# A change to a kernel

A Trainium2 kernel in raw Bass. Each change is traced through the code before it is run; then its result is given, and at the end why.

## The inputs

The reference program's inputs, by name, type and shape:

~~~text
L0_attn_x: float32 [16, 512, 128]
L0_attn_norm1_w: float32 [128]
L0_attn_in_proj_w: float32 [548, 128]
L0_attn_conv_w: float32 [288, 4]
L0_attn_conv_b: float32 [288]
L0_attn_A_log: float32 [4, 16]
L0_attn_dt_bias: float32 [4]
L0_attn_D: float32 [4]
L0_attn_out_proj_w: float32 [128, 256]
L0_attn_norm2_w: float32 [128]
L0_attn_gate_w: float32 [352, 128]
L0_attn_up_w: float32 [352, 128]
L0_attn_down_w: float32 [128, 352]
L0_ffn_weight_q: int8 [128, 128]
L0_ffn_weight_scale: float32 [128]
L0_ffn_bias: float32 [128]
~~~

## The kernel

This version passes the check below. Parts that the changes do not touch are left out, as marked.

~~~python
from contextlib import ExitStack
import numpy as np
import concourse.bass as bass
from concourse import mybir
ALU = mybir.AluOpType
ACT = mybir.ActivationFunctionType
AX = mybir.AxisListType
F32 = mybir.dt.float32
BF16 = mybir.dt.bfloat16
I8 = mybir.dt.int8
I32 = mybir.dt.int32
P = 128
NB, SEQ = 16, 512
BP = 2
PAIRS = NB // BP
T = BP * SEQ
NT = T // P
CB = SEQ // P
NH, DH, NS = 4, 64, 16
DI = NH * DH
NF = 352
FT = [128, 128, 96]
SUB = 32
NSUB = P // SUB
TAPS = 4
BCW = T // 4
LANES_IN = 16 * 2 * BP
ROUND = 1.5 * 2.0 ** 23
TWO_PI = 6.283185
BIG = 1e35
SEM_DMA = 16
C_CW, C_CB, C_BCW, C_BCB, C_D, C_DTB, C_ALOG, C_N1, C_N2 = 0, 8, 10, 14, 15, 17, 18, 19, 20
N_COLS = 21
R_ID, R_ONES, R_MASK, R_ALOG, R_WS, R_BIAS, R_SEL = 0, 1, 2, 3, 4, 5, 6
N_ROWS = 7
HL = P // BP
MID, OWN, NR = 4, 20, 24
def reused(engine, sem, n):
    if not (isinstance(n, int) and n == 0):
        engine.wait_ge(sem, n)
def build(nc, x, w_in, w_rep, w_gu, w_out, w_down, w_q, cols, rows, out):
    x_t = x.rearrange("b (c p) d -> (b c) p d", p=P)
    out_t = out.rearrange("b (c p) d -> (b c) p d", p=P)
    with ExitStack() as ctx:
        def sb(name, shape, dt=F32):
            return ctx.enter_context(nc.sbuf_tensor(name, shape, dt))
        def ps(name, shape, dt=F32):
            return ctx.enter_context(nc.psum_tensor(name, shape, dt))
        def sems(names):
            return [ctx.enter_context(nc.semaphore(n)) for n in names.split()]
        win = sb("win", [P, 2 * DI + 2 * NS])
        wrep = sb("wrep", [P, HL])
        wgu = sb("wgu", [P, 2, NF])
        wo = sb("wo", [P, 2, P])
        wd = sb("wd", [P, 3, P])
        wq8 = sb("wq8", [P, P // 4], I32)
        wq = sb("wq", [P, P], BF16)
        col = sb("col", [P, N_COLS])
        row = sb("row", [P, N_ROWS, P])
        identb = sb("identb", [P, P], BF16)
        selc = sb("selc", [P, HL])
        omega = sb("omega", [P, 1])
        ones = sb("ones", [P, SEQ])
        tiny = sb("tiny", [P, 1])
        quarter = sb("quarter", [P, 1])
        nquarter = sb("nquarter", [P, 1])
        mhalf = sb("mhalf", [P, NT])
        eps = sb("eps", [P, 2, NT])
        turn = sb("turn", [P, 1])
        part = sb("part", [P, 3, NT])
        xa = sb("xa", [P, NT, P])
        xf = sb("xf", [P, NT, P])
        xnx = sb("xnx", [P, 3, NT, P + 1])
# ... lines 74 to 81 left out
        hst = sb("hst", [P, 2, NT])
        xrT = sb("xrT", [P, 2, BP, SEQ + TAPS - 1])
        xqT = sb("xqT", [P, 2, T], BF16)
        u = sb("u", [P, 2, 2, T])
# ... lines 86 to 116 left out
        hnT = sb("hnT", [P, T])
        sg = sb("sg", [P, T])
        ff = sb("ff", [P, 3, T])
        g = sb("g", [P, NT, P])
        res = sb("res", [P, NT, P])
        W0 = ps("W0", [P, T])
        W1 = ps("W1", [P, T])
        W2 = ps("W2", [P, T])
        X = ps("X", [P, SEQ])
        Xc = X[:, 0:DH * (CB - 1)].rearrange("p (d j) -> p d j", j=CB - 1)
        Y = ps("Y", [P, SEQ])
# ... lines 128 to 130 left out
         stats, halves, joined, mean_var, rstd_t, rstd, r1_t, r1, xn_ready, shift, amax, xscale, rxs, xr_ready, xs_t, xq_ready) = sems(
            "first_in later_in xa_in xf_in out_done pool_set scaled_first scaled_later alog_set ones_set act_set "
            "stats halves joined mean_var rstd_t rstd r1_t r1 xn_ready shift amax xscale rxs xr_ready xs_t xq_ready")
        (xrT_mm, xrT_ready, xqT_mm, xqT_ready, dt_mm, u_mm, bc_mm, ss_mm, z_mm, rep_mm, uT_mm,
         u_tap, u_conv, u_ready, bc_tap, bc_conv, bc_silu, bc_sq, ss_ln, bcn_ready,
         sz_ready, uT_ready) = sems(
            "xrT_mm xrT_ready xqT_mm xqT_ready dt_mm u_mm bc_mm ss_mm z_mm rep_mm uT_mm "
            "u_tap u_conv u_ready bc_tap bc_conv bc_silu bc_sq ss_ln bcn_ready "
            "sz_ready uT_ready")
        (sp_min, sp_exp, sp_ln, dt_ready, x2, lg_ready, sr_steps, atan_in, atan, turns,
         th_ready, th_round, frac, sin_ready, fabs, cos_ready, big_ready, own_diff, block_diff,
         own_exp, rx_ready, rt_in, rho_ready, k_dt, k_b, k_parts, q_c, q_parts, kc_in, qf_in,
         ncos_ready, qd_ready, qa_ready, qc_ready, q0_ready, ke_ready) = sems(
            "sp_min sp_exp sp_ln dt_ready x2 lg_ready sr_steps atan_in atan turns "
            "th_ready th_round frac sin_ready fabs cos_ready big_ready own_diff block_diff "
            "own_exp rx_ready rt_in rho_ready k_dt k_b k_parts q_c q_parts kc_in qf_in "
            "ncos_ready qd_ready qa_ready qc_ready q0_ready ke_ready")
        (keT_mm, keT_ready, g_mm, gs_ready, within_mm, ku_mm, state, o_mm, skip_added, yg_ready, out_mm, h_ready,
         h_sq, h_rstd, hn_ready, hnT_mm, hnT_ready, gu_mm, gsilu, ff_ready, down_mm,
         gq_mm, g_scaled, g_wscaled, g_bias, g_ready, s_ready, sg_done, part_ready, res_ready) = sems(
            "keT_mm keT_ready g_mm gs_ready within_mm ku_mm state o_mm skip_added yg_ready out_mm h_ready "
            "h_sq h_rstd hn_ready hnT_mm hnT_ready gu_mm gsilu ff_ready down_mm "
            "gq_mm g_scaled g_wscaled g_bias g_ready s_ready sg_done part_ready res_ready")
        ident = row[:, R_ID, :]
        first_loads = [(col[:], cols), (row[:, 0:R_SEL], rows[:, 0:R_SEL]), (win[:], w_in), (wrep[:], w_rep), (wq8[:], w_q)]
        later_loads = [(row[:, R_SEL:], rows[:, R_SEL:]), (wgu[:], w_gu), (wo[:], w_out), (wd[:], w_down)]
        FIRST = SEM_DMA * len(first_loads)
        LATER = SEM_DMA * len(later_loads)
        POOL_SET_FIRST = 13
        def c(k, n=1):
            return col[:, k:k + n]
        qc = qcb[:, :, 0:NSUB * P].rearrange("p c (i t) -> p c i t", t=P)
        q_own = qcb[:].rearrange("p c (i t) -> p c i t", t=P + SUB)[:, :, :, 0:SUB]
        def xn_of(m):
            return xnx[:, m % 3, :, 0:P]
        def g_of(k):
            return xa if k == PAIRS - 1 else g
        gate_place = (W1[:, 0:SEQ], W1[:, SEQ:T], W0[:, SEQ:T])
        up_place = (W2[:, 0:SEQ], W2[:, SEQ:T], X[:])
        block = ctx.enter_context(nc.Block())
        def stages(stage):
            for k in range(-1, PAIRS):
                stage(k, k % 2)
        def has_cur(k):
            return not isinstance(k, int) or k >= 0
        def has_next(k):
            return not isinstance(k, int) or k + 1 < PAIRS
        def has_norm(k):
            return not isinstance(k, int) or k + 2 < PAIRS
        def has_load(k):
            return not isinstance(k, int) or k + 3 < PAIRS
        def chunks(a):
            return a.rearrange("p (c t) -> p c t", t=P) if len(a.shape) == 2 else a.rearrange("p b (c t) -> p (b c) t", t=P)
        @block.sync
        def _(sp_):
            def tokens(t, q, first=0, n=NT):
                return t[bass.ds(q * NT + first, n)].rearrange("c p d -> p c d")
            sp_.dma_start(xa[:], tokens(x_t, 0)).then_inc(xa_in, SEM_DMA)
            for to, frm in first_loads:
                sp_.dma_start(to, frm).then_inc(first_in, SEM_DMA)
            for to, frm in later_loads:
                sp_.dma_start(to, frm).then_inc(later_in, SEM_DMA)
            def load_x(m):
                sp_.wait_ge(xn_ready, NT * m)
                sp_.dma_start(xa[:], tokens(x_t, m)).then_inc(xa_in, SEM_DMA)
            load_x(1)
            def lanes(to, frm, part, sem):
                for phase in range(2):
                    for b in range(BP):
                        sp_.dma_start(to[phase::2, CB * b:CB * b + CB], part(frm[HL * b:HL * b + HL], phase)).then_inc(sem, SEM_DMA)
            def stage(k, par):
                n = k + 1
                if has_cur(k):
                    reused(sp_, res_ready, 2 * k)
                    sp_.dma_start(xf[:], tokens(x_t, k)).then_inc(xf_in, SEM_DMA)
                if has_next(k):
                    sp_.wait_ge(rx_ready, n + 1)
                    lanes(rt, rx, lambda a, phase: a, rt_in)
                    if has_cur(k) and has_load(k):
                        load_x(k + 3)
                    sp_.wait_ge(k_parts, n + 1)
                    lanes(kc, kk, lambda a, phase: a[:, 1 - phase].rearrange("p (c t) -> p c t", t=P), kc_in)
                    sp_.wait_ge(q_parts, n + 1)
                    lanes(qf, qq, lambda a, phase: a[:, phase].rearrange("p (c t) -> p c t", t=P), qf_in)
                    if not has_cur(k):
                        load_x(k + 3)
                if has_cur(k):
                    for b in range(BP):
                        if not has_next(k) and b:
                            for i in range(2):
                                sp_.wait_ge(res_ready, 2 * k + 2 + i)
                                c0 = CB + i * CB // 2
                                sp_.dma_start(tokens(out_t, k, c0, CB // 2), res[:, c0:c0 + CB // 2]).then_inc(out_done, SEM_DMA)
                            continue
                        sp_.wait_ge(res_ready, 2 * k + b + 1)
                        sp_.dma_start(tokens(out_t, k, CB * b, CB), res[:, CB * b:CB * b + CB]).then_inc(out_done, SEM_DMA)
            stages(stage)
            sp_.wait_ge(out_done, SEM_DMA * (BP * PAIRS + 1))
        @block.gpsimd
        def _(pool):
            TT = nc.gpsimd.tensor_tensor
            nc.gpsimd.memset(mhalf[:], -0.5).then_inc(pool_set, 1)
            nc.gpsimd.memset(eps[:, 0, :], 1e-5).then_inc(pool_set, 1)
            nc.gpsimd.memset(eps[:, 1, :], 1e-6).then_inc(pool_set, 1)
            nc.gpsimd.memset(xnx[:, :, :, P:], float(np.sqrt(P * 1e-6))).then_inc(pool_set, 1)
            nc.gpsimd.memset(lgx[:, :, 0:1], 0.0).then_inc(pool_set, 1)
            for i, v in enumerate((-0.5, 1.0 / P, 0.25)):
# ... lines 238 to 278 left out
            def factors_of_h(k, b):
                js = slice(CB * b, CB * b + CB)
                pool.wait_ge(h_sq, NT * k + CB * b + CB)
                TT(hst[:, 1, js], hst[:, 0, js], mhalf[:, js], ALU.pow).then_inc(h_rstd, 1)
            def scale_and_bias(k):
                gk = g_of(k)
# ... lines 285 to 288 left out
            def last_stage(k):
                for b in range(BP):
                    cc = slice(CB * b, CB * b + CB)
                    factors_of_h(k, b)
                    pool.wait_ge(g_ready, k + 1)
                    pool.wait_ge(xf_in, SEM_DMA * (k + 1))
                    pool.wait_ge(out_done, SEM_DMA * BP * k)
                    if b == 0:
                        pool.wait_ge(yg_ready, 4 * k + 4)
                    else:
                        pool.wait_ge(hn_ready, 2 * k + 2)
                    TT(res[:, cc], xa[:, cc], xn_of(k)[:, cc], ALU.mult).then_inc(sg_done, 1)
                    pool.wait_ge(sg_done, 2 * k + b + 1)
                    TT(res[:, cc], res[:, cc], xf[:, cc], ALU.add).then_inc(part_ready, 1)
# ... lines 303 to 373 left out
        def _(pe):
            mm, transpose = nc.tensor.matmul, nc.tensor.transpose
            def project_sequence(W, w, par, b):
                return mm(W[:, SEQ * b:SEQ * b + SEQ], w, xrT[:, par, b, TAPS - 1:], start=True, stop=True)
            def project(W, w, par, sem):
                for b in range(BP):
                    i_ = project_sequence(W, w, par, b)
                i_.then_inc(sem, 1)
            def spread_bc(W, sel, which):
                for j in range(4):
                    b, half = divmod(j, 2)
# ... lines 385 to 395 left out
            def front_bc(m, par):
                pe.wait_ge(xrT_ready, 2 * m + 2)
                for j in range(4):
                    b, t0 = divmod(BCW * j, SEQ)
                    i_ = mm(Y[32 * j:32 * j + 32, 0:BCW + TAPS - 1], win[:, 2 * DI:2 * DI + 2 * NS],
                            xrT[:, par, b, t0:t0 + BCW + TAPS - 1], start=True, stop=True)
                i_.then_inc(bc_mm, 1)
            def front_dt(m, par):
                for b in range(BP):
                    i_ = mm(X[HL * b:HL * b + HL, :], wrep[:], xrT[:, par, b, TAPS - 1:], start=True, stop=True)
                i_.then_inc(dt_mm, 1)
            def u_to_tokens(half, n, par, W):
                for j in range(CB):
                    for c_ in range(2):
                        t0 = (half * CB + j) * P
                        i_ = transpose(W[:, DI * j + P * c_:DI * j + P * c_ + P], u[:, par, c_, t0:t0 + P], ident)
                i_.then_inc(uT_mm, 1)
            def keys_to_tokens(k, b):
                for j in range(CB - 1):
                    i_ = transpose(Y[:, P * j:P * j + P], ke[:, CB * b + j, :], ident)
                i_.then_inc(keT_mm, 1)
            def scores(k, b, c_):
                W = (W1, W2)[c_]
                last = [None, None]
                for j in range(CB):
                    for i in range(NSUB):
                        s0 = SUB * i
                        for e in range(2):
                            r = slice(32 * (2 * c_ + e), 32 * (2 * c_ + e) + 32)
                            last[e] = mm(W[s0:s0 + SUB, SEQ * e + P * j + s0:SEQ * e + P * j + P],
                                         kc[r, CB * b + j, s0:s0 + SUB], qc[r, CB * b + j, i, s0:], start=True, stop=True)
                last[0].then_inc(g_mm, 1)
                last[1].then_inc(g_mm, 1)
# ... lines 429 to 438 left out
            def outputs_within(k, b, c_):
# ... lines 440 to 442 left out
                for j in range(CB):
                    for e in range(2):
                        hh = 2 * c_ + e
                        i_ = mm(W0[DH * e:DH * e + DH, SEQ * c_ + P * j:SEQ * c_ + P * j + P],
                                uT[:, CB * b + j, DH * hh:DH * hh + DH], gs[:, hh, P * j:P * j + P], start=(j == 0),
                                stop=(j == 0), skip_group_check=True)
                i_.then_inc(within_mm, 1)
            def outputs_from_state(k, b):
                pe.wait_ge(q0_ready, k + 1)
                pe.wait_ge(state, 2 * k + b + 1)
                for j in range(1, CB):
                    for e in range(2):
                        for c_ in range(2):
                            r = slice(32 * (2 * c_ + e), 32 * (2 * c_ + e) + 32)
                            i_ = mm(W0[DH * e:DH * e + DH, SEQ * c_ + P * j:SEQ * c_ + P * j + P], sbd[r, :, j - 1],
                                    q0[r, CB * b + j, :], start=False, stop=True, skip_group_check=True)
                i_.then_inc(o_mm, 2)
            def output_projection(k, par, b):
                W = (Y, W0)[b]
                for j in range(CB):
                    for c_ in range(2):
                        i_ = mm(W[:, P * j:P * j + P], u[:, par, c_, SEQ * b + P * j:SEQ * b + P * j + P], wo[:, c_, :],
                                start=(c_ == 0), stop=(c_ == 1))
                i_.then_inc(out_mm, 1)
            def quantised_branch(k, par, b, W=Y):
                if b and W is Y and has_next(k):
                    pe.wait_ge(g_scaled, NT * k + CB)
                for j in range(CB):
                    i_ = mm(W[:, P * j:P * j + P], xqT[:, par, SEQ * b + P * j:SEQ * b + P * j + P], wq[:],
                            start=True, stop=True)
                i_.then_inc(gq_mm, 1)
            def gate_up_sequence(k, W, which, f, b):
                w = FT[f]
                return mm(W[0:w, SEQ * b:SEQ * b + SEQ], wgu[:, which, P * f:P * f + w], hnT[:, SEQ * b:SEQ * b + SEQ],
                          start=True, stop=True)
            def gate_up(k, W, which, f):
                for b in range(BP):
                    if which == 0 and f == 0:
                        pe.wait_ge(hnT_ready, 2 * k + b + 1)
                    i_ = gate_up_sequence(k, W, which, f, b)
                i_.then_inc(gu_mm, 1)
            def normalised_to_features(k, W, b):
                pe.wait_ge(hn_ready, 2 * k + b + 1)
                for j in range(CB):
                    i_ = transpose(W[:, P * j:P * j + P], hn[:, CB * b + j, :], ident)
                i_.then_inc(hnT_mm, 1)
            def down(k, b):
                for j in range(CB * b, CB * b + CB):
                    for f in range(3):
                        w = FT[f]
                        i_ = mm(W0[:, P * j:P * j + P], ff[0:w, f, P * j:P * j + P], wd[0:w, f, :],
                                start=(f == 0), stop=(f == 2))
                i_.then_inc(down_mm, 1)
            def last_stage(k, par):
                pe.wait_ge(uT_ready, 2 * k + 2)
                scores(k, 0, 1)
                pe.wait_ge(g_scaled, NT * k + CB)
                state_terms(k, 0)
                pe.wait_ge(s_ready, 2 * k)
                outputs_within(k, 0, 0)
                outputs_within(k, 0, 1)
                outputs_from_state(k, 0)
                scores(k, 1, 0)
                pe.wait_ge(keT_ready, 2 * k + 1)
                pe.wait_ge(g_scaled, NT * (k + 1))
                keys_to_tokens(k, 1)
                scores(k, 1, 1)
                state_terms(k, 1)
                pe.wait_ge(yg_ready, 4 * k + 2)
                output_projection(k, par, 0)
                outputs_within(k, 1, 0)
                outputs_within(k, 1, 1)
                outputs_from_state(k, 1)
                pe.wait_ge(state, 2 * k + 2)
                keep_busy(X[:], 1)
                normalised_to_features(k, X[:], 0)
                pe.wait_ge(hnT_ready, 2 * k + 1)
                pe.wait_ge(gs_ready, NH * (2 * k + 2))
                def half(W, which, f, b):
                    i_ = mm(W[0:FT[f], :], wgu[:, which, P * f:P * f + FT[f]], hnT[:, SEQ * b:SEQ * b + SEQ], start=True, stop=True)
                    i_.then_inc(gu_mm, 1)
                def gate_half(f, b):
                    if b:
                        pe.wait_ge(gsilu, 3 * k + f + 1)
                    half(gate_place[f], 0, f, b)
                def up_half(f, b):
                    if b:
                        pe.wait_ge(ff_ready, 3 * k + f + 1)
                    half(up_place[f], 1, f, b)
                gate_half(0, 0)
                up_half(0, 0)
                pe.wait_ge(yg_ready, 4 * k + 4)
                output_projection(k, par, 1)
                gate_half(1, 0)
                up_half(1, 0)
                gate_half(2, 0)
                up_half(2, 0)
                normalised_to_features(k, Y[:], 1)
                pe.wait_ge(hnT_ready, 2 * k + 2)
                for f in range(3):
                    gate_half(f, 1)
                    up_half(f, 1)
                down(k, 0)
                pe.wait_ge(ff_ready, 3 * k + 6)
                for i in range(2):
                    for j in range(CB // 2 * i, CB // 2 * i + CB // 2):
                        for f in range(3):
                            w = FT[f]
                            i_ = mm((Y[:], W1[:])[i][:, P * j:P * j + P], ff[0:w, f, SEQ + P * j:SEQ + P * j + P], wd[0:w, f, :],
                                    start=(f == 0), stop=(f == 2))
                    i_.then_inc(down_mm, 1)
            def keep_busy(W, n):
                for _ in range(n):
                    mm(W, ones[:, 0:P], ones[:], start=True, stop=True)
# ... lines 557 to 561 left out
            def z_last(n, par, b, W):
                mm(W, win[:, P:DI], xrT[:, par, b, TAPS - 1:], start=True, stop=True).then_inc(z_mm, 1)
            def decays_to_compact(n, W):
                pe.wait_ge(bcn_ready, n + 1)
                spread_bc(W, row[:, R_SEL, 0:HL], 0)
                spread_bc(W, selc, 1)
            def sum_squares(n):
                pe.wait_ge(bc_sq, n + 1)
                mm(Y[:, 0:BCW], row[:, R_ONES, :], bcs[:], start=True, stop=True).then_inc(ss_mm, 1)
            def quantised_to_features(n):
                pe.wait_ge(xq_ready, n + 1)
                pe.wait_ge(ss_ln, 4 * n + 1)
                for j in range(NT):
                    i_ = transpose(Yb[:, P * j:P * j + P], xq[:, j, :], identb[:])
                i_.then_inc(xqT_mm, 1)
            def parts_in_place(n):
                pe.wait_ge(kc_in, LANES_IN * (n + 1))
                pe.wait_ge(qd_ready, n + 1)
                pe.wait_ge(qc_ready, 3 * (n + 1))
# ... lines 581 to 610 left out
            def stage(k, par):
# ... lines 612 to 648 left out
                decays_to_compact(n, W2)
                project_sequence(W1, win[:, DI:DI + P], nxt, 1).then_inc(u_mm, 1)
                pe.wait_ge(state, 2 * k + 2)
                z_last(n, nxt, 0, X[:])
# ... lines 653 to 656 left out
                pe.wait_ge(h_ready, 2 * k + 2)
                normalised_to_features(k, W0[:, 0:SEQ], 0)
                z_last(n, nxt, 1, Y[:])
                pe.wait_ge(hnT_ready, 2 * k + 1)
                gate_up_sequence(k, W0, 0, 0, 0)
                normalised_to_features(k, W0[:, SEQ:T], 1)
                pe.wait_ge(sz_ready, 3 * n + 1)
                gate_up_sequence(k, W2, 1, 0, 0)
                pe.wait_ge(hnT_ready, 2 * k + 2)
                gate_up_sequence(k, W0, 0, 0, 1).then_inc(gu_mm, 1)
                gate_up_sequence(k, W2, 1, 0, 1).then_inc(gu_mm, 1)
                pe.wait_ge(sz_ready, 3 * n + 3)
                quantised_branch(k, par, 0)
                pe.wait_ge(gsilu, 3 * k + 1)
                gate_up(k, W0, 0, 1)
                pe.wait_ge(u_conv, 6 * n + 3)
                project(W1, win[:, DI + P:2 * DI], nxt, u_mm)
                pe.wait_ge(ff_ready, 3 * k + 1)
                gate_up(k, W2, 1, 1)
                pe.wait_ge(gsilu, 3 * k + 2)
                gate_up(k, W0, 0, 2)
                quantised_branch(k, par, 1)
                pe.wait_ge(ff_ready, 3 * k + 2)
                gate_up(k, W2, 1, 2)
                if has_norm(k):
                    front_tokens(k + 2, (X, Y), NT * (k + 1))
                else:
                    quantised_branch(n, nxt, 0, X)
                    pe.wait_ge(g_scaled, NT * (k + 1))
                    quantised_branch(n, nxt, 1)
                pe.wait_ge(gsilu, 3 * k + 3)
                pe.wait_ge(ff_ready, 3 * k + 3)
                down(k, 0)
                if has_norm(k):
                    front_bc(k + 2, par)
                    front_dt(k + 2, par)
                pe.wait_ge(u_ready, 2 * n + 2)
                u_to_tokens(0, n, nxt, W1)
                u_to_tokens(1, n, nxt, W2)
                pe.wait_ge(ke_ready, n + 1)
                if has_norm(k):
                    pe.wait_ge(bc_conv, 3 * (k + 2) + 3)
                else:
                    pe.wait_ge(g_scaled, NT * (n + 1))
                keys_to_tokens(n, 0)
                parts_in_place(n)
                pe.wait_ge(uT_ready, 2 * n + 1)
                scores(n, 0, 0)
                down(k, 1)
            stages(stage)
        @block.scalar
        def _(act):
            A = nc.scalar.activation
            act.wait_ge(first_in, FIRST)
            act.preload_act_table_set("natural_log_exp_and_others")
            A(omega[:], c(C_ALOG), ACT.Exp, scale=0.5).then_inc(act_set, 1)
            A(row[:, R_ALOG, :], row[:, R_ALOG, :], ACT.Exp, scale=-0.5).then_inc(alog_set, 1)
            A(identb[:], ident, ACT.Copy).then_inc(act_set, 1)
            act.wait_ge(pool_set, POOL_SET_FIRST)
            act.wait_ge(ones_set, 1)
            act.wait_ge(act_set, 7)
            def evacuate_keys(k, b):
                act.wait_ge(keT_mm, 2 * k + b + 1)
                reused(act, ku_mm, 2 * k + b)
                A(keT[:], chunks(Y[:, 0:P * (CB - 1)]), ACT.Copy).then_inc(keT_ready, 1)
            def evacuate_u(n, half, W):
                act.wait_ge(uT_mm, 2 * n + half + 1)
                A(uT[:, CB * half:CB * half + CB, :], W[:].rearrange("p (c d) -> p c d", d=DI), ACT.Copy).then_inc(uT_ready, 1)
            def squares(k, b):
                act.wait_ge(h_ready, 2 * k + b + 1)
                for j in range(CB * b, CB * b + CB):
                    A(hnx[:, j, :], xnx[:, k % 3, j, :], ACT.Square, accum_out=hst[:, 0, j:j + 1]).then_inc(h_sq, 1)
            def evacuate_hnT(k, W, b):
                act.wait_ge(hnT_mm, 2 * k + b + 1)
                A(hnT[:, SEQ * b:SEQ * b + SEQ], W, ACT.Copy).then_inc(hnT_ready, 1)
            def scale_quantised(k, b):
                act.wait_ge(gq_mm, 2 * k + b + 1)
                if b == 0:
                    reused(act, res_ready, 2 * k if has_next(k) else 0)
                W = X if b == 0 and not has_next(k) else Y
                for j in range(CB):
                    A(g_of(k)[:, CB * b + j, :], W[:, P * j:P * j + P], ACT.Copy,
                      scale=xscl[:, k % 3, CB * b + j:CB * b + j + 1]).then_inc(g_scaled, 1)
            def own_decays(n):
                act.wait_ge(own_diff, 2 * (n + 1))
                A(ekq[:], ekq[:], ACT.Exp, scale=0.5).then_inc(own_exp, 1)
            def block_decays(n):
                act.wait_ge(block_diff, 4 * (n + 1))
                A(rx[:], rx[:], ACT.Exp, scale=0.5).then_inc(rx_ready, 1)
            def chunk_decays(n):
                act.wait_ge(rt_in, LANES_IN * (n + 1))
                reused(act, state, 2 * n)
                over = rt[:, :, NSUB - 1].rearrange("p (b j) -> p b j", j=CB)[:, :, 1:CB - 1]
                A(rho[:, :, :, 1:], over.unsqueeze(2).broadcast_to([P, BP, DH, CB - 2]), ACT.Copy).then_inc(rho_ready, 1)
            def place_own_queries(n):
                act.wait_ge(qf_in, LANES_IN * (n + 1))
                reused(act, g_mm, 2 * NH * n)
                A(q_own, qf[:].rearrange("p c (k t) -> p c k t", t=SUB), ACT.Copy).then_inc(qd_ready, 1)
            def last_tap(n, c_, par):
                act.wait_ge(u_mm, 2 * n + c_ + 1)
                A(u[:, par, c_, :], (W2 if n == 0 and c_ else W1)[:], ACT.Identity, bias=c(C_CB + c_),
                  scale=c(C_CW + TAPS * c_ + TAPS - 1)).then_inc(u_tap, 1)
            def front_tokens(m, par, W):
                for b in range(BP):
                    act.wait_ge(xrT_mm, 2 * m + b + 1)
                    A(xrT[:, par, b, TAPS - 1:], W[b][:], ACT.Copy).then_inc(xrT_ready, 1)
            def front_tap(m):
                act.wait_ge(bc_mm, m + 1)
                reused(act, bcn_ready, m)
                A(bc[:], Y[:, TAPS - 1:TAPS - 1 + BCW], ACT.Identity, bias=c(C_BCB), scale=c(C_BCW + TAPS - 1)).then_inc(bc_tap, 1)
            def silu_bc(m):
                act.wait_ge(bc_conv, 3 * m + 3)
                A(bc[:], bc[:], ACT.Silu).then_inc(bc_silu, 1)
                act.wait_ge(bc_silu, m + 1)
                A(bcs[:], bc[:], ACT.Square).then_inc(bc_sq, 1)
            def softplus(m):
                act.preload_act_table_set("natural_log_exp_and_others")
                act.wait_ge(sp_min, m + 1)
                A(dt[:], dt[:], ACT.Exp).then_inc(sp_exp, 1)
                act.wait_ge(sp_exp, m + 1)
                A(dt[:], dt[:], ACT.Ln, bias=1.0).then_inc(sp_ln, 1)
# ... lines 778 to 788 left out
            def norms_of_bc(n):
                for i, (fn, arg) in enumerate(((ACT.Ln, {"bias": floor[:]}), (ACT.Exp, {"scale": 0.5}), (ACT.Ln, {"bias": tiny[:]}),
# ... lines 791 to 793 left out
                    else:
                        act.wait_ge(ss_ln, 4 * n + i)
                    A(bcs[:], Y[:, 0:BCW] if i == 0 else bcs[:], fn, **arg).then_inc(ss_ln, 1)
            def evacuate_quantised(n, par):
                act.wait_ge(xqT_mm, n + 1)
                A(xqT[:, par, :], Yb, ACT.Copy).then_inc(xqT_ready, 1)
            def half_angles(n):
                act.wait_ge(atan_in, n + 1)
                A(sr[:], sr[:], ACT.Arctan).then_inc(atan, 1)
                act.wait_ge(atan, n + 1)
                A(sr[:], sr[:], ACT.Copy, scale=2.0 / TWO_PI).then_inc(turns, 1)
# ... lines 805 to 820 left out
            def silu_u(n, par, c_):
                act.wait_ge(u_conv, 6 * n + 3 * c_ + 3)
                A(u[:, par, c_, :], u[:, par, c_, :], ACT.Silu).then_inc(u_ready, 1)
            def silu_z(n, W):
                act.wait_ge(z_mm, 3 * n + (2 if n else 1))
                A(sz[:, 0, :], W[:], ACT.Silu).then_inc(sz_ready, 1)
            def silu_z_last(n, b, W):
                act.wait_ge(z_mm, 3 * n + 2 + b)
                A(sz[:, 1, SEQ * b:SEQ * b + SEQ], W, ACT.Silu).then_inc(sz_ready, 1)
            def first_stage():
                act.preload_act_table_set("silu_and_others")
# ... lines 832 to 861 left out
            def silu_g(k):
                act.wait_ge(g_bias, k + 1)
                A(g_of(k)[:], g_of(k)[:], ACT.Silu).then_inc(g_ready, 1)
            def last_stage(k):
                def gate_half(f, b):
                    w = FT[f]
                    act.wait_ge(gu_mm, 6 * k + 6 * b + 2 * f + 1)
                    if f or b:
                        act.wait_ge(ff_ready, 3 * k + 3 * b + f - (0 if f else 2))
                    A(sg[0:w, SEQ * b:SEQ * b + SEQ], gate_place[f][0:w, :], ACT.Silu).then_inc(gsilu, 1)
                evacuate_keys(k, 1)
                silu_g(k)
                squares(k, 0)
                evacuate_hnT(k, X[:], 0)
                gate_half(0, 0)
                squares(k, 1)
                gate_half(1, 0)
                gate_half(2, 0)
                evacuate_hnT(k, Y[:], 1)
                for f in range(3):
                    gate_half(f, 1)
            def stage(k, par):
                n, nxt = k + 1, 1 - par
                has_n = has_next(k)
                if not has_cur(k):
                    first_stage()
                    return
                if not has_n:
                    last_stage(k)
                    return
                root_of_steps(n)
                norms_of_bc(n)
                own_decays(n)
                evacuate_keys(k, 1)
                block_decays(n)
                act.preload_act_table_set("trig_and_small")
                evacuate_quantised(n, nxt)
                half_angles(n)
                if has_norm(k):
                    normalise(k + 2)
                sines(n, True)
                squares(k, 0)
                def gate(f):
                    w = FT[f]
                    act.wait_ge(gu_mm, 6 * k + (1, 3, 5)[f])
                    reused(act, ff_ready, 3 * k + f)
                    A(sg[0:w, :], W0[0:w, :], ACT.Silu).then_inc(gsilu, 1)
                act.preload_act_table_set("silu_and_others")
                squares(k, 1)
                evacuate_hnT(k, W0[:, 0:SEQ], 0)
                silu_z(n, W2)
                last_tap(n, 0, nxt)
                evacuate_hnT(k, W0[:, SEQ:T], 1)
                silu_z_last(n, 0, X[:])
                silu_z_last(n, 1, Y[:])
                chunk_decays(n)
                gate(0)
                gate(1)
                last_tap(n, 1, nxt)
                scale_quantised(k, 0)
                silu_u(n, nxt, 0)
                gate(2)
                scale_quantised(k, 1)
                if has_norm(k):
                    front_tokens(k + 2, par, (X, Y))
                    silu_u(n, nxt, 1)
                    place_own_queries(n)
                    front_tap(k + 2)
                    silu_g(k)
                    evacuate_u(n, 0, W1)
                    silu_bc(k + 2)
                    softplus(k + 2)
                    evacuate_u(n, 1, W2)
                else:
                    silu_u(n, nxt, 1)
                    scale_quantised(n, 0)
                    scale_quantised(n, 1)
                    place_own_queries(n)
                    evacuate_u(n, 0, W1)
                    evacuate_u(n, 1, W2)
                    silu_g(k)
                evacuate_keys(n, 0)
            stages(stage)
        @block.vector
        def _(dve):
            V = nc.vector
            def token_stats(m):
                dve.wait_ge(xa_in, SEM_DMA * (m + 1))
                if m == 1:
                    dve.wait_ge(mean_var, NT)
                elif m:
                    dve.wait_ge(halves, 3 * (m - 1))
                for j in range(NT):
                    V.bn_stats(bst[:, j, :], xa[:, j, :]).then_inc(stats, 1)
                if m == 0:
                    dve.wait_ge(stats, NT)
                    V.memset(turn[:], 0.0)
                    for j in range(NT):
                        V.bn_aggr(mv[:, j, 0:2], bst[:, j, :]).then_inc(mean_var, 1)
# ... lines 961 to 970 left out
            def token_maxima(m):
                V.tensor_reduce(st[:, 5, :], xn_of(m), AX.X, ALU.max, apply_absolute_value=True).then_inc(amax, 1)
            def token_scales(m):
                dve.wait_ge(amax, m + 1)
                V.tensor_scalar(xscl[:, m % 3, :], st[:, 5, :], 1e-6, 1.0 / 127.0, ALU.max, ALU.mult).then_inc(xscale, 1)
                dve.wait_ge(xscale, m + 1)
                V.reciprocal(st[:, 7, :], xscl[:, m % 3, :]).then_inc(rxs, 1)
            def quantise(m):
                dve.wait_ge(rxs, m + 1)
                if m > 1:
                    dve.wait_ge(hnT_mm, 2 * (m - 1))
                V.tensor_tensor(hn[:], xn_of(m), st[:, 7, :].unsqueeze(2).broadcast_to([P, NT, P]), ALU.mult).then_inc(xs_t, 1)
            def round_quantised(m):
                dve.wait_ge(xs_t, m + 1)
                reused(dve, xqT_mm, m)
                V.tensor_scalar(xq[:], hn[:], ROUND, ROUND, ALU.add, ALU.subtract).then_inc(xq_ready, 1)
# ... lines 987 to 996 left out
            def mask_scores(k, b, c_):
                if b or not isinstance(k, int) or k > 0:
                    dve.wait_ge(within_mm, 4 * k + 2 * b - 1 + c_)
                dve.wait_ge(g_mm, NH * (2 * k + b) + 2 * c_ + 2)
                V.tensor_tensor(gs[:, 2 * c_:2 * c_ + 2, :].rearrange("p e (c t) -> p (e c) t", t=P),
                                chunks((W1, W2)[c_][:]), mask2, ALU.mult).then_inc(gs_ready, 2)
            def advance_state(k, b):
                dve.wait_ge(ku_mm, 2 * k + b + 1)
# ... lines 1005 to 1022 left out
            def add_mixer(k, par, b):
                cc = slice(CB * b, CB * b + CB)
                dve.wait_ge(out_mm, 2 * k + b + 1)
                V.tensor_tensor(xn_of(k)[:, cc], chunks((Y[:], W0[:, 0:SEQ])[b]), xn_of(k)[:, cc], ALU.add).then_inc(h_ready, 1)
            def add_down(k, b):
                cc = slice(CB * b, CB * b + CB)
                dve.wait_ge(down_mm, 2 * k + b + 1)
                V.tensor_tensor(xn_of(k)[:, cc], chunks(W0[:])[:, cc], xn_of(k)[:, cc], ALU.add).then_inc(s_ready, 1)
            def scale_later_weights():
                dve.wait_ge(later_in, LATER)
                V.tensor_scalar(wgu[:], wgu[:], c(C_N2), float(np.sqrt(P)), ALU.mult, ALU.mult).then_inc(scaled_later, 1)
                dve.wait_ge(alog_set, 1)
                V.tensor_tensor(selc[:], row[:, R_SEL, HL:], row[:, R_ALOG, 0:HL], ALU.mult).then_inc(scaled_later, 1)
            def rms_normalise_h(k, b):
                dve.wait_ge(h_rstd, 2 * k + b + 1)
                cc = slice(CB * b, CB * b + CB)
                V.tensor_tensor(hn[:, cc], xn_of(k)[:, cc], hst[:, 1, cc].unsqueeze(2).broadcast_to([P, CB, P]),
                                ALU.mult).then_inc(hn_ready, 1)
            V.memset(ones[:], 1.0).then_inc(ones_set, 1)
            V.memset(resets[:, :, 1:], 1.0).then_inc(act_set, 1)
# ... lines 1043 to 1056 left out
            def front(m):
                dve.wait_ge(bc_tap, m + 1)
                for i in range(TAPS - 1):
                    if i:
                        dve.wait_ge(bc_conv, 3 * m + i)
                    V.scalar_tensor_tensor(bc[:], Y[:, i:i + BCW], c(C_BCW + i), bc[:], ALU.mult, ALU.add).then_inc(bc_conv, 1)
                dve.wait_ge(dt_mm, m + 1)
                V.tensor_scalar(dt[:], X[:], c(C_DTB), 40.0, ALU.add, ALU.min).then_inc(sp_min, 1)
            def steps(m):
                dve.wait_ge(sp_ln, m + 1)
                V.scalar_tensor_tensor(dt[:], X[:], c(C_DTB), dt[:], ALU.add, ALU.max).then_inc(dt_ready, 1)
            def last_stage(k, par):
                def feed_half(f, b):
                    w, tt = FT[f], slice(SEQ * b, SEQ * b + SEQ)
                    dve.wait_ge(gu_mm, 6 * k + 6 * b + 2 * f + 2)
                    dve.wait_ge(gsilu, 3 * k + 3 * b + f + 1)
                    V.tensor_tensor(ff[0:w, f, tt], sg[0:w, tt], up_place[f][0:w, :], ALU.mult).then_inc(ff_ready, 1)
                def result(first, n, W, done):
                    cc = slice(first, first + n)
                    dve.wait_ge(down_mm, done)
                    V.tensor_tensor(xa[:, cc], W, xa[:, cc], ALU.mult).then_inc(s_ready, 1)
                    dve.wait_ge(s_ready, done)
                    V.tensor_tensor(res[:, cc], res[:, cc], xa[:, cc], ALU.add).then_inc(res_ready, 1)
                mask_scores(k, 0, 1)
                advance_state(k, 0)
                add_skip(k, par, 0)
                gate_outputs(k, par, 0)
                mask_scores(k, 1, 0)
                mask_scores(k, 1, 1)
                advance_state(k, 1)
                add_mixer(k, par, 0)
                add_skip(k, par, 1, range(1))
                rms_normalise_h(k, 0)
                add_skip(k, par, 1, range(1, 2))
                gate_outputs(k, par, 1)
                feed_half(0, 0)
                add_mixer(k, par, 1)
                feed_half(1, 0)
                rms_normalise_h(k, 1)
                feed_half(2, 0)
                for f in range(3):
                    feed_half(f, 1)
                dve.wait_ge(part_ready, 1)
                result(0, CB, chunks(W0[:, 0:SEQ]), 2 * k + 1)
                dve.wait_ge(part_ready, 2)
                for i in range(2):
                    result(CB + i * CB // 2, CB // 2, chunks((Y[:], W1[:])[i][:, P * i * CB // 2:P * (i + 1) * CB // 2]), 2 * k + 2 + i)
            def stage(k, par):
                n, nxt = k + 1, 1 - par
                cur, has_n = has_cur(k), has_next(k)
                flat = "p c t -> p (c t)"
                def feed(f):
                    w = FT[f]
                    dve.wait_ge(gu_mm, 6 * k + (2, 4, 6)[f])
                    dve.wait_ge(gsilu, 3 * k + f + 1)
                    V.tensor_tensor(ff[0:w, f, :], sg[0:w, :], W2[0:w, :], ALU.mult).then_inc(ff_ready, 1)
                def sum_decays():
                    dve.wait_ge(lg_ready, n + 1)
                    reused(dve, block_diff, 4 * n)
                    V.tensor_tensor_scan(big[:].rearrange(flat), resets[:].rearrange(flat), lgx[:].rearrange(flat), 0.0,
                                         ALU.mult, ALU.add).then_inc(big_ready, 1)
                def half_angles():
                    dve.wait_ge(sr_steps, 3 * n + 3)
                    V.scalar_tensor_tensor(sr[:], dt[:], omega[:], sr[:], ALU.mult, ALU.mult).then_inc(atan_in, 1)
                def normalise_bc():
                    dve.wait_ge(ss_ln, 4 * n + 4)
                    reused(dve, rep_mm, 2 * n)
                    V.tensor_tensor(bcn[:], bc[:], bcs[:], ALU.mult).then_inc(bcn_ready, 1)
                def angles():
                    dve.wait_ge(turns, n + 1)
                    reused(dve, fabs, n)
                    V.tensor_tensor_scan(th[:, 1:], ones[:], sr[:], 0.0, ALU.mult, ALU.add).then_inc(th_ready, 1)
                def angle_fractions():
                    dve.wait_ge(th_ready, n + 1)
# ... lines 1131 to 1134 left out
                def halves(a):
                    return a.rearrange("p (f t) -> p f t", f=2)
                def spread(W, which):
                    return W[:].rearrange("p (f w t) -> p f w t", f=2, t=BCW)[:, :, which]
                def key_base(WB):
                    dve.wait_ge(k_dt, n + 1)
                    dve.wait_ge(rep_mm, 2 * n + 2)
                    V.tensor_tensor(halves(kb[:]), halves(kb[:]), spread(WB, 0), ALU.mult).then_inc(k_b, 1)
# ... lines 1143 to 1147 left out
                def key_steps():
                    dve.wait_ge(own_exp, n + 1)
                    V.scalar_tensor_tensor(kb[:], ekq[:, 0].rearrange(flat), BIG, dt[:], ALU.min, ALU.mult).then_inc(k_dt, 1)
                def query_base(WB):
                    V.scalar_tensor_tensor(halves(qm[:]), halves(ekq[:, 1].rearrange(flat)), BIG, spread(WB, 1), ALU.min, ALU.mult).then_inc(q_c, 1)
# ... lines 1153 to 1206 left out
                add_mixer(k, par, 0)
                key_base(W2)
                query_base(W2)
                add_mixer(k, par, 1)
                rms_normalise_h(k, 0)
                keys()
                rms_normalise_h(k, 1)
                queries()
                convolve(n, nxt, 0, W1)
                feed(0)
                if has_norm(k):
                    rms_normalise(k + 2)
                feed(1)
                convolve(n, nxt, 1, W1, range(1))
                feed(2)
                convolve(n, nxt, 1, W1, range(1, TAPS - 1))
                if has_load(k):
                    token_stats(k + 3)
                if has_norm(k):
                    token_maxima(k + 2)
                add_down(k, 0)
                if has_norm(k):
                    front(k + 2)
                    token_scales(k + 2)
                    quantise(k + 2)
                mask_scores(n, 0, 0)
                if has_norm(k):
                    round_quantised(k + 2)
                    steps(k + 2)
                add_down(k, 1)
            stages(stage)
def kernel(**inputs):
    import concourse.bacc as bacc
    from concourse.bass_utils import run_bass_kernel_spmd
    v = {k.replace("L0_attn_", "a_").replace("L0_ffn_", "f_"): np.asarray(a) for k, a in inputs.items()}
    f = np.float32
    w = v["a_in_proj_w"]
    two_i = 2 * DI + 2 * NS
    w_in = np.ascontiguousarray(w[:two_i].T)
    w_rep = np.ascontiguousarray(np.repeat(w[two_i:], NS, axis=0).T)
    w_gu = np.ascontiguousarray(np.stack([v["a_gate_w"].T, v["a_up_w"].T], axis=1))
    w_out = np.ascontiguousarray(v["a_out_proj_w"].T.reshape(2, P, P).transpose(1, 0, 2))
    w_down = np.zeros((P, 3, P), f)
    for i, n in enumerate(FT):
        w_down[:n, i] = v["a_down_w"].T[P * i:P * i + n]
    w_q = np.ascontiguousarray(v["f_weight_q"].T).view(np.int32)
    cols = np.zeros((P, N_COLS), f)
    cw, cb = v["a_conv_w"], v["a_conv_b"]
    for m in range(2):
        cols[:, C_CW + TAPS * m:C_CW + TAPS * m + TAPS] = cw[P * m:P * m + P]
        cols[:, C_CB + m] = cb[P * m:P * m + P]
        cols[:, C_D + m] = np.repeat(v["a_D"], DH)[P * m:P * m + P]
    cols[:, C_BCW:C_BCW + TAPS] = np.tile(cw[DI:], (4, 1))
    cols[:, C_BCB] = np.tile(cb[DI:], 4)
    cols[:, C_DTB] = np.tile(np.repeat(v["a_dt_bias"], NS), BP)
    alog = np.tile(v["a_A_log"].reshape(HL), BP)
    cols[:, C_ALOG] = alog
    cols[:, C_N1] = v["a_norm1_w"]
    cols[:, C_N2] = v["a_norm2_w"]
    lane = np.arange(P)
    rows = np.zeros((P, N_ROWS, P), f)
    rows[:, R_ID] = np.eye(P)
    sel = (lane[:, None] % 32 == np.arange(HL) % NS).astype(f)
    rows[:, R_SEL, :HL] = sel
    rows[:, R_SEL, HL:] = np.roll(sel, NS, axis=0)
    rows[:, R_ONES] = (lane[:, None] // NS == lane // NS).astype(f)
    rows[:, R_MASK] = (lane[:, None] <= lane).astype(f)
    rows[:, R_ALOG] = alog
    rows[:, R_WS] = v["f_weight_scale"]
    rows[:, R_BIAS] = v["f_bias"]
    nc = bacc.Bacc("TRN2", target_bir_lowering=False, num_devices=1)
    arrays = {"x": v["a_x"], "w_in": w_in, "w_rep": w_rep, "w_gu": w_gu, "w_out": w_out, "w_down": w_down,
              "w_q": w_q, "cols": cols, "rows": rows}
    aps = [nc.dram_tensor(f"in_{k}", a.shape, mybir.dt.from_np(a.dtype), kind="ExternalInput").ap()
           for k, a in arrays.items()]
    out = nc.dram_tensor("out", v["a_x"].shape, F32, kind="ExternalOutput").ap()
    build(nc, *aps, out)
    r = run_bass_kernel_spmd(nc, [{f"in_{k}": np.ascontiguousarray(a) for k, a in arrays.items()}], core_ids=[0])
    return r.results[0]["out"]
~~~

## The check

Each version is built for the chip and then run in the instruction-level simulator with its race detector on. The run must end, and the outputs must be finite and agree with the reference within bounds. A version can fail by a data race, a semaphore race, a deadlock, NaN or inf, wrong values, a read of memory that it has not written, or a refusal by the build. The simulator fills memory that was never written with NaN and refuses most reads of bytes that still belong to an earlier tile.

## Change 1, to the kernel above

~~~diff
--- before.py
+++ after.py
@@ -20,6 +20,7 @@
 DI = NH * DH
 NF = 352
 FT = [128, 128, 96]
+REST = SEQ + SEQ // 2
 SUB = 32
 NSUB = P // SUB
 TAPS = 4
@@ -52,7 +53,7 @@
         wrep = sb("wrep", [P, HL])
         wgu = sb("wgu", [P, 2, NF])
         wo = sb("wo", [P, 2, P])
-        wd = sb("wd", [P, 3, P])
+        wd = sb("wd", [P, 5, P])
         wq8 = sb("wq8", [P, P // 4], I32)
         wq = sb("wq", [P, P], BF16)
         col = sb("col", [P, N_COLS])
@@ -146,10 +147,10 @@
             "own_exp rx_ready rt_in rho_ready k_dt k_b k_parts q_c q_parts kc_in qf_in "
             "ncos_ready qd_ready qa_ready qc_ready q0_ready ke_ready")
         (keT_mm, keT_ready, g_mm, gs_ready, within_mm, ku_mm, state, o_mm, skip_added, yg_ready, out_mm, h_ready,
-         h_sq, h_rstd, hn_ready, hnT_mm, hnT_ready, gu_mm, gsilu, ff_ready, down_mm,
+         h_sq, h_rstd, hn_ready, hnT_mm, hnT_ready, gu_mm, gsilu, ff_ready, down_mm, rest_mm,
          gq_mm, g_scaled, g_wscaled, g_bias, g_ready, s_ready, sg_done, part_ready, res_ready) = sems(
             "keT_mm keT_ready g_mm gs_ready within_mm ku_mm state o_mm skip_added yg_ready out_mm h_ready "
-            "h_sq h_rstd hn_ready hnT_mm hnT_ready gu_mm gsilu ff_ready down_mm "
+            "h_sq h_rstd hn_ready hnT_mm hnT_ready gu_mm gsilu ff_ready down_mm rest_mm "
             "gq_mm g_scaled g_wscaled g_bias g_ready s_ready sg_done part_ready res_ready")
         ident = row[:, R_ID, :]
         first_loads = [(col[:], cols), (row[:, 0:R_SEL], rows[:, 0:R_SEL]), (win[:], w_in), (wrep[:], w_rep), (wq8[:], w_q)]
@@ -475,7 +476,18 @@
                 w = FT[f]
                 return mm(W[0:w, SEQ * b:SEQ * b + SEQ], wgu[:, which, P * f:P * f + w], hnT[:, SEQ * b:SEQ * b + SEQ],
                           start=True, stop=True)
+            def gate_up_rest(W, which):
+                for b in range(BP):
+                    mm(W[64 * b:64 * b + 64, 0:SEQ], wgu[:, which, 2 * P:2 * P + 64], hnT[:, SEQ * b:SEQ * b + SEQ],
+                       start=True, stop=True)
+                for q in range(4):
+                    i_ = mm(W[32 * q:32 * q + 32, SEQ:REST], wgu[:, which, 2 * P + 64:NF], hnT[:, SEQ // 2 * q:SEQ // 2 * q + SEQ // 2],
+                            start=True, stop=True)
+                i_.then_inc(gu_mm, 1)
             def gate_up(k, W, which, f):
+                if f == 2:
+                    gate_up_rest(W, which)
+                    return
                 for b in range(BP):
                     if which == 0 and f == 0:
                         pe.wait_ge(hnT_ready, 2 * k + b + 1)
@@ -493,6 +505,29 @@
                         i_ = mm(W0[:, P * j:P * j + P], ff[0:w, f, P * j:P * j + P], wd[0:w, f, :],
                                 start=(f == 0), stop=(f == 2))
                 i_.then_inc(down_mm, 1)
+            def down_whole(k, b):
+                for j in range(CB * b, CB * b + CB):
+                    for f in range(2):
+                        first = j == CB * b and f == 0
+                        mm(W0[:, P * j:P * j + P], ff[:, f, P * j:P * j + P], wd[:, f, :], start=first, stop=first,
+                           skip_group_check=True)
+            def down_rest(k):
+                for i in range(CB):
+                    for b in range(BP):
+                        r, j = slice(64 * b, 64 * b + 64), CB * b + i
+                        mm(W0[:, P * j:P * j + P], ff[r, 2, P * i:P * i + P], wd[r, 3, :], start=False, stop=True,
+                           skip_group_check=True)
+                for i in range(CB):
+                    if i == CB // 2:
+                        pe.wait_ge(rest_mm, k + 1)
+                    for b in range(BP):
+                        r, j = slice(32 * (2 * b + i // 2), 32 * (2 * b + i // 2) + 32), CB * b + i
+                        t0 = SEQ + P * (i % 2)
+                        i_ = mm(W0[:, P * j:P * j + P], ff[r, 2, t0:t0 + P], wd[r, 4, :], start=False, stop=True,
+                                skip_group_check=True)
+                    if i == CB // 2 - 1:
+                        i_.then_inc(rest_mm, 1)
+                i_.then_inc(down_mm, 2)
             def last_stage(k, par):
                 pe.wait_ge(uT_ready, 2 * k + 2)
                 scores(k, 0, 1)
@@ -685,11 +720,14 @@
                     pe.wait_ge(g_scaled, NT * (k + 1))
                     quantised_branch(n, nxt, 1)
                 pe.wait_ge(gsilu, 3 * k + 3)
-                pe.wait_ge(ff_ready, 3 * k + 3)
-                down(k, 0)
+                pe.wait_ge(ff_ready, 3 * k + 2)
+                down_whole(k, 0)
                 if has_norm(k):
                     front_bc(k + 2, par)
                     front_dt(k + 2, par)
+                down_whole(k, 1)
+                pe.wait_ge(ff_ready, 3 * k + 3)
+                down_rest(k)
                 pe.wait_ge(u_ready, 2 * n + 2)
                 u_to_tokens(0, n, nxt, W1)
                 u_to_tokens(1, n, nxt, W2)
@@ -702,7 +740,6 @@
                 parts_in_place(n)
                 pe.wait_ge(uT_ready, 2 * n + 1)
                 scores(n, 0, 0)
-                down(k, 1)
             stages(stage)
         @block.scalar
         def _(act):
@@ -905,7 +942,10 @@
                     w = FT[f]
                     act.wait_ge(gu_mm, 6 * k + (1, 3, 5)[f])
                     reused(act, ff_ready, 3 * k + f)
-                    A(sg[0:w, :], W0[0:w, :], ACT.Silu).then_inc(gsilu, 1)
+                    if f == 2:
+                        A(sg[:, 0:REST], W0[:, 0:REST], ACT.Silu).then_inc(gsilu, 1)
+                    else:
+                        A(sg[0:w, :], W0[0:w, :], ACT.Silu).then_inc(gsilu, 1)
                 act.preload_act_table_set("silu_and_others")
                 squares(k, 1)
                 evacuate_hnT(k, W0[:, 0:SEQ], 0)
@@ -928,9 +968,9 @@
                     place_own_queries(n)
                     front_tap(k + 2)
                     silu_g(k)
-                    evacuate_u(n, 0, W1)
                     silu_bc(k + 2)
                     softplus(k + 2)
+                    evacuate_u(n, 0, W1)
                     evacuate_u(n, 1, W2)
                 else:
                     silu_u(n, nxt, 1)
@@ -1109,7 +1149,8 @@
                     w = FT[f]
                     dve.wait_ge(gu_mm, 6 * k + (2, 4, 6)[f])
                     dve.wait_ge(gsilu, 3 * k + f + 1)
-                    V.tensor_tensor(ff[0:w, f, :], sg[0:w, :], W2[0:w, :], ALU.mult).then_inc(ff_ready, 1)
+                    cols_ = REST if f == 2 else T
+                    V.tensor_tensor(ff[:, f, 0:cols_], sg[:, 0:cols_], W2[:, 0:cols_], ALU.mult).then_inc(ff_ready, 1)
                 def sum_decays():
                     dve.wait_ge(lg_ready, n + 1)
                     reused(dve, block_diff, 4 * n)
@@ -1224,16 +1265,16 @@
                     token_stats(k + 3)
                 if has_norm(k):
                     token_maxima(k + 2)
-                add_down(k, 0)
                 if has_norm(k):
                     front(k + 2)
                     token_scales(k + 2)
                     quantise(k + 2)
+                add_down(k, 0)
+                add_down(k, 1)
+                if has_norm(k):
+                    steps(k + 2)
+                    round_quantised(k + 2)
                 mask_scores(n, 0, 0)
-                if has_norm(k):
-                    round_quantised(k + 2)
-                    steps(k + 2)
-                add_down(k, 1)
             stages(stage)
 def kernel(**inputs):
     import concourse.bacc as bacc
@@ -1246,9 +1287,11 @@
     w_rep = np.ascontiguousarray(np.repeat(w[two_i:], NS, axis=0).T)
     w_gu = np.ascontiguousarray(np.stack([v["a_gate_w"].T, v["a_up_w"].T], axis=1))
     w_out = np.ascontiguousarray(v["a_out_proj_w"].T.reshape(2, P, P).transpose(1, 0, 2))
-    w_down = np.zeros((P, 3, P), f)
+    w_down = np.zeros((P, 5, P), f)
     for i, n in enumerate(FT):
         w_down[:n, i] = v["a_down_w"].T[P * i:P * i + n]
+    w_down[:, 3] = np.tile(w_down[0:64, 2], (2, 1))
+    w_down[:, 4] = np.tile(w_down[64:96, 2], (4, 1))
     w_q = np.ascontiguousarray(v["f_weight_q"].T).view(np.int32)
     cols = np.zeros((P, N_COLS), f)
     cw, cb = v["a_conv_w"], v["a_conv_b"]
~~~

### Trace

1. Hunks in diff order.
- `REST = SEQ + SEQ // 2` = 768.
- `wd` goes from `[P, 3, P]` to `[P, 5, P]`, 1024 bytes more per partition.
- Semaphore `rest_mm` is added to the tuple and to the name string.
- `gate_up_rest` replaces the body of `gate_up` for f == 2. It touches W0 or W2, columns 0:768, and `gu_mm`.
- `down_whole` and `down_rest` are new. They touch W0, `ff`, `wd[:, 3]`, `wd[:, 4]`, `rest_mm` and `down_mm`.
- PE `stage`: `down(k, 0)` and `down(k, 1)` give way to whole 0, front, whole 1, rest. The `ff_ready` wait is split.
- ACT: gate 2 covers `[:, 0:REST]`, and `evacuate_u(n, 0, W1)` moves behind `softplus`.
- DVE: feed 2 covers 768 columns. Both `add_down` calls follow `quantise`, then `steps`, `round_quantised`, `mask_scores`.
- Host: `w_down` gets planes 3 and 4.

2. Names and loads. `rest_mm` stands after `down_mm` in both lists, so the unpacking keeps its order. The load `(wd[:], w_down)` takes `[128, 5, 128]` on both sides. `LATER` counts transfers, still 4 × 16. `w_down[:, 3]` is rows 0..63 of plane 2 tiled twice. `w_down[:, 4]` is rows 64..95 tiled four times. Both have 128 rows, and both are filled after the loop has filled plane 2. The last stage reads planes 0..2 only, which are unchanged.

3. Layout of the third feature tile. For b = 0, 1, features 256..319 go to partitions `64 * b`, columns 0:512, from `hnT` columns 512b. For q = 0..3, features 320..351 go to partitions `32 * q`, columns 512:768, from tokens 256q..256q+255. The first pair fills bank 0 and the four fill bank 1, 256 columns each, so no output crosses a bank. All have K = 128, so they are column tiles of one row group. The Trainium skill's PSUM page lets different column tiles share a bank on disjoint partitions. Each has `start=True`, which clears only the quadrants it writes. Every partition of columns 0:768 is written before ACT reads `W0[:, 0:REST]` and DVE reads `W2[:, 0:cols_]`.

4. Does the reading side pick the same tokens? In the 64-row part, `r` = 64b and columns P*i are tokens 512b + 128i, written to W0 tile j = 4b + i. That matches. In the 32-row part, q = 2b + i//2 and t0 = 512 + 128(i%2), so the token is 256q + 128(i%2) = 512b + 128i. For b = 1, i = 3: q = 3, t0 = 640, token 768 + 128 = 896 = 128 × 7. It matches. `wd[r, 3, :]` and `wd[r, 4, :]` hold the tiled weights on the same partitions as `ff[r, ...]`, starting at 0/64 and 0/32/64/96. Values and placement agree.

5. Accumulation bits. `down_whole(k, 0)` starts with j = 0, f = 0, `start=True`. This clears all four quadrants of W0's bank 0 and overwrites columns 0:128. Then j = 0, f = 1 adds. For j = 1, f = 0 the flag is absent but the bit is clear, so it overwrites; f = 1 adds. j = 3 ends bank 0 the same way. `down_whole(k, 1)` starts at j = 4, clearing bank 1 only. `down_rest` adds everywhere, since every bit is set by then. Could something between clear the bits? `front_bc` writes Y and `front_dt` writes X. No W0 writer stands between, so the sums are two whole tiles plus 64 plus 32 features, 352 in all.

6. Row tiles in one bank. The Trainium skill's PSUM page says different row tiles may not write one bank × quadrant together. In the 64-row loop, rows 0:64 always write bank 0 and rows 64:128 always bank 1. In the 32-row loop, i = 0, 1 use rows 0:32 for bank 0 and rows 64:96 for bank 1. For i = 2, 3 they are rows 32:64 for bank 0 and rows 96:128 for bank 1. Is rows 0:32 against rows 32:64 in bank 0 open? The i = 1, b = 1 matmul carries `rest_mm` and PE waits `k + 1` before i = 2. The TensorE page has matmuls completing in program order, so that increment covers b = 0 as well. The 64-row to 32-row step shares the row group on each bank. The whole-K matmuls overlap every row group. This closes at `pe.wait_ge(rest_mm, k + 1)`: k = 0 waits for 1, k = 6 waits for 7, with one increment per stage.

7. W0 and W2 reuse. `down_whole` overwrites W0 behind `gsilu` 3k+3, after gate 2's read. It reads `ff[:, 0]` and `ff[:, 1]` behind `ff_ready` 3k+2. `ff[:, 2]` is read behind 3k+3. `u_to_tokens(1, n, nxt, W2)` needs feed 2's read of W2 finished; the 3k+3 wait still precedes it. `gu_mm` gets one increment for each f == 2 call, so the thresholds 6k+5 and 6k+6 hold.

8. `down_mm` rises by 2 at the end of `down_rest`. At k = 0 it goes 0 to 2, satisfying 1 and 2. By k = 6 it is 14. The last stage waits 15, 16, 17 and its own increments supply them. DVE reads W0 only after every PE write of it.

9. Deadlock search for a middle stage, k = 3. PE passes `down_whole(k, 0)` after feed 1 and gate 2, then issues `front_bc` and `front_dt`. ACT `front_tap` precedes `silu_bc`. DVE `front` needs `bc_tap` and `dt_mm`; the PE work behind them, `front_bc` and `front_dt`, is issued before `down_rest`. PE then needs `ff_ready` 3k+3, and feed 2 is ahead of `front` on DVE. `quantise` waits `hnT_mm` 2(k+1), reached early in the stage. The two `add_down` calls then have `down_mm`. `steps` needs `sp_ln`: ACT `softplus` needs `bc_conv` and `sp_min` from `front`, and now no `evacuate_u`. `mask_scores` needs `scores(n, 0, 0)`, hence `uT_ready` 2n+1, which ACT gives after `softplus`, whose inputs DVE has already supplied. No printed cycle arises. `silu_g` depends on Pool lines partly left out; no moved DVE work that it could newly need is visible.

10. Stage k = 6 has no norm work. DVE runs `add_down` twice, then `mask_scores(n, 0, 0)`. PE runs both whole parts, the rest, then the u transposes and scores. The orders agree. ACT keeps `evacuate_u` before `silu_g` in that branch, unchanged.

11. The moved `steps`. It reads X, written by `front_dt`. It used to precede `add_down(k, 1)`, so a wait on `s_ready` 2k+2 used to imply that X had been read. Does a consumer lean on that? In the printed last stage `state_terms(k, 0)` stands before the `s_ready` wait. The normal stage's lines between are left out, so the X guard there cannot be read; no printed line shows dependence on the old order. Against `gs_ready` the new order is stronger, because `steps` now precedes `mask_scores`.

12. Other moved reads. `add_down` touches slot k % 3 of `xnx`, while `quantise` reads slot (k+2) % 3. `round_quantised` still waits `xs_t`. Y is safe for `keys_to_tokens` behind `bc_conv` 3(k+2)+3. W1 is rewritten by scores only after `uT_ready` 2n+1, which still comes from the moved `evacuate_u(n, 0, W1)`. Next stage's writes to `ff` wait for `gu_mm`, which PE increments after `down_rest` in matmul completion order.

13. Legality: ACT writes `sg` in SBUF from PSUM. DVE has a single PSUM input, W2. The matmul operands are in SBUF with aligned starts. `wd` grows by 1 KiB, and one more semaphore is used.

14. Forecast. No fault is found in the printed lines. The riskiest new access is the 32-row accumulation into W0 from two row tiles of one bank, closed by `pe.wait_ge(rest_mm, k + 1)`. The remaining doubt is an unseen wait that relied on `steps` preceding `s_ready`. A pass is expected.

Verdict before the run: it passes the check (chance of passing: 83 in 100).

### Result

The version passed the check. It also gave the right result on a Trainium2 chip.

## Why change 1 passed

A near version failed with a data race:

~~~text
PsumBankConflict: PSUM bank conflict (core 0): PE WRITE(W0) and the earlier PE WRITE(W0) both use PSUM bank 0, partitions 0-31, and nothing orders them: the earlier instruction is PE instruction #410 and engine PE is only synchronized with PE instructions through #377. PSUM collision: two Tensor Engine matmuls from different row tiles (stationary operands at SBUF partitions 0 and 32, tiling mode 32x128) write the same PSUM bank quadrant (partitions 0-127 and 0-127) without ordering. The PE array runs different row tiles of one tiling mode concurrently; on trn2 this is NRT error 1004 (PSUM_COLLISION) at 4 or more fp32 columns per matmul and silently wrong sums at 1-2 columns.
[cut]
~~~

From that version to this one:

~~~diff
--- before.py
+++ after.py
@@ -148,8 +148,8 @@
             "ncos_ready qd_ready qa_ready qc_ready q0_ready ke_ready")
         (keT_mm, keT_ready, g_mm, gs_ready, within_mm, ku_mm, state, o_mm, skip_added, yg_ready, out_mm, h_ready,
-         h_sq, h_rstd, hn_ready, hnT_mm, hnT_ready, gu_mm, gsilu, ff_ready, down_mm,
+         h_sq, h_rstd, hn_ready, hnT_mm, hnT_ready, gu_mm, gsilu, ff_ready, down_mm, rest_mm,
          gq_mm, g_scaled, g_wscaled, g_bias, g_ready, s_ready, sg_done, part_ready, res_ready) = sems(
             "keT_mm keT_ready g_mm gs_ready within_mm ku_mm state o_mm skip_added yg_ready out_mm h_ready "
-            "h_sq h_rstd hn_ready hnT_mm hnT_ready gu_mm gsilu ff_ready down_mm "
+            "h_sq h_rstd hn_ready hnT_mm hnT_ready gu_mm gsilu ff_ready down_mm rest_mm "
             "gq_mm g_scaled g_wscaled g_bias g_ready s_ready sg_done part_ready res_ready")
         ident = row[:, R_ID, :]
@@ -519,4 +519,6 @@
                            skip_group_check=True)
                 for i in range(CB):
+                    if i == CB // 2:
+                        pe.wait_ge(rest_mm, k + 1)
                     for b in range(BP):
                         r, j = slice(32 * (2 * b + i // 2), 32 * (2 * b + i // 2) + 32), CB * b + i
@@ -524,4 +526,6 @@
                         i_ = mm(W0[:, P * j:P * j + P], ff[r, 2, t0:t0 + P], wd[r, 4, :], start=False, stop=True,
                                 skip_group_check=True)
+                    if i == CB // 2 - 1:
+                        i_.then_inc(rest_mm, 1)
                 i_.then_inc(down_mm, 2)
             def last_stage(k, par):
~~~

The place most exposed to failure is the 32-row half of `down_rest`. For b = 0 it takes rows 0:32 when i is 0 or 1 and rows 32:64 when i is 2 or 3, yet all four matmuls write bank 0 of W0. For b = 1 the rows are 64:96, then 96:128, all into bank 1.

The rule comes from the PSUM skill page and from the message: two matmuls from different row tiles of one tiling mode may not write one bank and quadrant unordered. Queue order does not suffice.

Here `i_.then_inc(rest_mm, 1)` sits on the i = 1, b = 1 matmul, and `pe.wait_ge(rest_mm, k + 1)` stands before i = 2. The TensorE skill page has matmuls complete in program order, so that increment also covers the b = 0 writes. There is one increment per stage, with waits of 1 to 7 for k = 0 to 6.

The near version lacks exactly this pair. Its message names W0, bank 0, partitions 0-31, operands at partitions 0 and 32, mode 32x128, and an earlier write #410 beyond the synchronised #377. That is likely an i = 0 or 1 matmul against an i = 2 or 3 matmul, both with b = 0. The 64-row loop keeps rows 0:64 on bank 0 and rows 64:128 on bank 1, so it forms no such pair.

The trace in hindsight. The forecast was right. Step 6 decided it: it singled out rows 0:32 against rows 32:64 in bank 0 and closed them at the `rest_mm` wait, which is the pair of row tiles in the near version's message. Steps 4, 5 and 8 recount correctly: token 896 is tile 7, the features sum to 352, and `down_mm` reaches 14 at k = 6.

Two steps rested on left-out lines: step 9 for the Pool work behind `silu_g`, and step 11 for the X guard once `steps` no longer precedes `add_down(k, 1)`. The simulator pass shows no deadlock and no reported race on X in this build. The chip run separately shows a right result, without showing which hidden line guards X.

To carry over. When a short contraction is split over row groups that accumulate into shared PSUM banks, list the row tile of every matmul per bank and quadrant, and require a completed-matmul semaphore wait or an explicit drain wherever the row tile changes to a disjoint one of the same tiling mode.
